# A change to a kernel

A Trainium2 kernel in raw Bass. Each change is traced through the code before it is run; then its result is given, and at the end why.

## The inputs

From the reference program:

~~~python
kernel_name = 'mk_xattn_ffn_d2_seqx_r8_64a6a6'
~~~

The reference program's inputs, by name, type and shape:

~~~text
x: float32 [4, 512, 128]
ctx_1024: float32 [4, 32, 128]
mask_BxS2_bf1: bool [4, 32]
L0_xattn_Wq: float32 [128, 128]
L0_xattn_bq: float32 [128]
L0_xattn_Wk: float32 [128, 128]
L0_xattn_bk: float32 [128]
L0_xattn_Wv: float32 [128, 128]
L0_xattn_bv: float32 [128]
L0_xattn_Wo: float32 [128, 128]
L0_xattn_bo: float32 [128]
L0_ffn_router_w: float32 [8, 128]
L0_ffn_w1: float32 [8, 128, 512]
L0_ffn_w2: float32 [8, 512, 128]
L1_xattn_Wq: float32 [128, 128]
L1_xattn_bq: float32 [128]
L1_xattn_Wk: float32 [128, 128]
L1_xattn_bk: float32 [128]
L1_xattn_Wv: float32 [128, 128]
L1_xattn_bv: float32 [128]
L1_xattn_Wo: float32 [128, 128]
L1_xattn_bo: float32 [128]
L1_ffn_router_w: float32 [128, 8]
L1_ffn_router_b: float32 [8]
L1_ffn_w1: float32 [8, 128, 1024]
L1_ffn_b1: float32 [8, 1024]
L1_ffn_w2: float32 [8, 512, 128]
L1_ffn_b2: float32 [8, 128]
~~~

## The kernel

This version passes the check below. Parts that the changes do not touch are left out, as marked.

~~~python
from contextlib import ExitStack
import numpy as np
import concourse.bass as bass
from concourse import mybir
from concourse.alu_op_type import AluOpType as ALU
ACT = mybir.ActivationFunctionType
F32 = mybir.dt.float32
F16 = mybir.dt.float16
BF16 = mybir.dt.bfloat16
I32 = mybir.dt.int32
U8 = mybir.dt.uint8
AX = mybir.AxisListType.X
P = 128
BATCH, SEQ, DIM = 4, 512, 128
KEYS, HEADS = 32, 16
HD = DIM // HEADS
TOKENS = BATCH * SEQ
TILES = TOKENS // P
GROUP = SEQ // P
GROUPS = TILES // GROUP
GW = GROUP * P
EXPERTS = 8
HID = 512
CH = HID // P
HK = HEADS * KEYS
HPC = P // KEYS
VW = HPC * (HD + 1)
BLOCK = 4
EPS = 1e-5
# ... lines 30 to 38 stand in the diff
    eng.wait_ge(sem, count + CREDIT)
def free(eng, sem, count):
# ... lines 41 to 61 stand in the diff
            if 0 <= step - lag < n:
                emit(step - lag)
def positive(eng, sem, count):
    if count > 0:
        eng.wait_ge(sem, count)
def build(nc, a, out):
    ctx = ExitStack()
    with ctx:
        def sb(name, shape, dt=F32):
            return ctx.enter_context(nc.sbuf_tensor(name, shape, dt))
        def sem(name):
            return ctx.enter_context(nc.semaphore(name))
        def cols(t, i, w=P):
            return t[:, bass.ds(i * w, w)]
        xn_dram = nc.dram_tensor("xn_rows", [TOKENS, DIM], F32, kind="Internal").ap()
        xx_dram = nc.dram_tensor("xn_x_rows", [TOKENS, 2 * DIM], F32, kind="Internal").ap()
        y_dram = nc.dram_tensor("expert_rows", [2 * TOKENS, DIM], F32, kind="Internal").ap()
        b1_dram = nc.dram_tensor("b1_parts", [3, EXPERTS * 2 * HID], BF16, kind="Internal").ap()
        b2_dram = nc.dram_tensor("b2_parts", [3, EXPERTS * DIM], BF16, kind="Internal").ap()
# ... lines 81 to 85 left out
        before = sb("before", [P, P], F16)
# ... lines 87 to 90 left out
        tile_no = sb("tile_no", [P, MAXT])
# ... lines 92 to 105 left out
        for L in range(2):
# ... lines 107 to 125 left out
        NB1, NB2 = EXPERTS * 2 * HID // P, EXPERTS * DIM // P
        bias_in = sb("bias_in", [P, NB1 + NB2])
        bias_left = sb("bias_left", [P, 2, NB1 + NB2])
        bias_parts = sb("bias_parts", [P, 3, NB1 + NB2], BF16)
        b1 = sb("b1", [3, EXPERTS * 2 * HID], BF16)
        b2 = sb("b2", [3, EXPERTS * DIM], BF16)
# ... lines 132 to 135 left out
        vareps, rstd, mr, nbias = (sb(n, [P, TILES]) for n in ("vareps", "rstd", "mr", "nbias"))
        vareps2, rstd2, mr2, nbias2 = (sb(n, [P, TILES]) for n in ("vareps2", "rstd2", "mr2", "nbias2"))
        xn = sb("xn", [P, 2 * GW])
# ... lines 139 to 159 left out
        cmp = sb("cmp", [P, EXPERTS * TILES])
        etile = sb("etile", [P, 4, EXPERTS])
        cmpj = sb("cmpj", [P, MAXT * EXPERTS])
        etabf = sb("etabf", [P, MAXT])
        etab = [sb("etab0", [P, MAXT], I32), sb("etab1", [P, MAXT], I32)]
        gate = [sb("gate0", [P, TILES]), sb("gate1", [P, TILES])]
        slotf = sb("slotf", [P, 2 * TILES])
        slot = [sb("slots_0", [P, 2 * TILES], I32), sb("slots_1", [P, 2 * TILES], I32)]
        slot_r = sb("slot_r", [P, 2 * TILES], I32)
        slot_j = sb("slot_j", [P, 2 * TILES], I32)
        rowf = sb("rowf", [P, 2 * TILES])
        colf = sb("colf", [P, 2 * TILES])
# ... lines 172 to 181 stand in the diff
        xkeep = sb("xkeep", [P, BLOCK * DIM])
        yout = xb
        psA = ctx.enter_context(nc.psum_tensor("psA", [P, 4 * 512], F32))
        psB = ctx.enter_context(nc.psum_tensor("psB", [P, 2 * 512], F32))
        psX = ctx.enter_context(nc.psum_tensor("psX", [P, 512], F32))
        psL = ctx.enter_context(nc.psum_tensor("psL", [P, 512], F32))
        def ps_scores(r):
            return psA[:, r * 512:r * 512 + HK]
        def ps_probsT(r):
            return psA[:, (2 + r) * 512:(2 + r) * 512 + HK]
# ... lines 192 to 198 stand in the diff
            "in_x0", "in_x1", "in_ctx", "in_w0", "in_w1", "in_b0", "in_small"))
        in_e0, in_e1, in_bias, parts_out, parts_in = map(sem, (
            "in_e0", "in_e1", "in_bias", "parts_out", "parts_in"))
        consts, zeroed = sem("consts"), sem("zeroed")
        ps_set, sb_set = sem("ps_set"), sem("sb_set")
        kT_ready, rep_ready = sem("kT_ready"), sem("rep_ready")
        mask_ready, kbd_ready = sem("mask_ready"), [sem("kbd0_ready"), sem("kbd1_ready")]
        vaug_ready = [sem("vaug0_ready"), sem("vaug1_ready")]
# ... lines 207 to 213 stand in the diff
        names = ["q_ps", "qT", "s_ps", "mx", "sh", "p", "pT_ps", "pT", "o_ps", "rs", "o", "oT_ps", "oT", "y_ps",
                 "x1", "xb", "stat2", "mv2", "veps2", "rstd2", "mr2", "nb2"]
        A = {n: sem(n) for n in names}
        landed = sem("landed")
        fnames = ["idx", "idx2", "keep", "T_ps", "xT", "h_ps", "act", "hid", "hT_ps", "hT", "y_ps", "y"]
# ... lines 219 to 225 stand in the diff
            "gpsimd": ("xb", "veps2", "rstd2", "mr2", "nb2"),
            "scalar": ("qT", "p", "pT", "oT"),
            "tensor": ("q_ps", "s_ps", "pT_ps", "o_ps", "oT_ps", "y_ps"),
            "vector": ("mx", "sh", "rs", "o", "x1", "stat2", "mv2"),
        }
        expert_makers = {
            "gpsimd": (("idx", "idx2"), ("idx", "idx2")), "tensor": (("T_ps", "h_ps", "hT_ps", "y_ps"),) * 2,
            "scalar": (("xT", "hid", "y"), ("xT", "act", "hT", "keep")), "vector": (("hT",), ("hid", "y")),
        }
        def give_credit(eng, name):
            for n in makers[name]:
                eng.sem_inc(A[n], CREDIT)
            for L in range(2):
                for n in expert_makers[name][L]:
                    eng.sem_inc(F[L][n], CREDIT)
        block = ctx.enter_context(nc.Block())
        @block.sync
        def _(sp):
            sp.sem_inc(landed, CREDIT)
            xr = a["x"].rearrange("b (t p) d -> p (b t) d", p=P)
            xv = x[:, :].rearrange("p (t d) -> p t d", d=DIM)
            sp.dma_start(ctx_sb[:, :], a["ctx_1024"].rearrange("b s d -> (b s) d")).then_inc(in_ctx, 16)
            sp.dma_start(xv[:, 0:GROUP, :], xr[:, 0:GROUP, :]).then_inc(in_x0, 16)
            for t, n in ((wk, "Wk"), (wv, "Wv"), (wq, "Wq"), (wo, "Wo")):
                sp.dma_start(t[0][:, :], a[f"L0_xattn_{n}"]).then_inc(in_w0, 16)
            sp.dma_start(xv[:, GROUP:, :], xr[:, GROUP:, :]).then_inc(in_x1, 16)
            for k, n in enumerate(("Wq", "Wk", "Wv", "Wo")):
                sp.dma_start(wload[:, k * DIM:(k + 1) * DIM], a[f"L1_xattn_{n}"]).then_inc(in_w1, 16)
            sp.dma_start(rw_in[:, :], a["L0_ffn_router_w"]).then_inc(in_w1, 16)
            sp.dma_start(bias_in[:, 0:NB1], a["L1_ffn_b1"].rearrange("e (q n) -> (e q) n", n=NB1)).then_inc(in_bias, 16)
            sp.dma_start(bias_in[:, NB1:], a["L1_ffn_b2"].rearrange("e (q n) -> (e q) n", n=NB2)).then_inc(in_bias, 16)
            for L, s_in in ((0, in_e0), (1, in_e1)):
                n1 = HID * (L + 1)
                sp.dma_start(w1[L][:, :].rearrange("p (e n) -> p e n", n=n1),
                             a[f"L{L}_ffn_w1"].rearrange("e c n -> c e n")).then_inc(s_in, 16)
                sp.dma_start(w2[L][:, :].rearrange("p (k d) -> p k d", d=DIM),
                             a[f"L{L}_ffn_w2"].rearrange("e (c p) d -> p (e c) d", p=P)).then_inc(s_in, 16)
# ... lines 263 to 290 stand in the diff
                pipelined(sp, SLOT_TILES[L], [(0, landed_rows)])
        @block.gpsimd
        def _(pool):
            give_credit(pool, "gpsimd")
# ... lines 295 to 298 left out
            pool.memset(carry[:, :], 1.0).then_inc(zeroed, 1)
            pool.memset(ones16[:, :], 1.0).then_inc(consts, 1)
            pool.memset(onesb[:, :], 1.0).then_inc(consts, 1)
            pool.memset(ones8[:, :], 1.0).then_inc(consts, 1)
# ... lines 303 to 308 stand in the diff
            for m, n, w in ((headmask, HEADS, HD), (groupmask, HPC, KEYS)):
                pool.affine_select(out=m[:, :], in_=m[:, :], compare_op=ALU.is_ge, fill=0.0, base=0,
                                   pattern=[[-w, n]], channel_multiplier=1).then_inc(zeroed, 1)
            pool.wait_ge(zeroed, 7)
            for m, n, w in ((headmask, HEADS, HD), (groupmask, HPC, KEYS)):
                pool.affine_select(out=m[:, :], in_=m[:, :], compare_op=ALU.is_ge, fill=0.0, base=w - 1,
                                   pattern=[[w, n]], channel_multiplier=-1).then_inc(consts, 1)
            pool.affine_select(out=before[:, :], in_=before[:, :], compare_op=ALU.is_gt, fill=0.0, base=0,
                               pattern=[[1, P]], channel_multiplier=-1).then_inc(consts, 1)
            pool.affine_select(out=carry[:, :], in_=carry[:, :], compare_op=ALU.not_equal, fill=0.0, base=0,
                               pattern=[[0, EXPERTS], [1, TILES]], channel_multiplier=0).then_inc(consts, 1)
            for t, pat, base, cm in (
                    (iota_row, [[1, P]], 0, 0), (iota_tiles, [[1, MAXT]], 0, 0), (tile_no, [[1, MAXT]], 0, 0),
                    (prefer, [[-1, EXPERTS]], EXPERTS, 0), (steps128, [[P, TILES]], 0, 0),
                    (token1[:, 0:TILES], [[P, TILES]], 1, 1), (token1[:, TILES:], [[-P, TILES]], -1, -1)):
                pool.iota(t[:, :], pat, base=base, channel_multiplier=cm,
                          allow_small_or_imprecise_dtypes=True).then_inc(consts, 1)
            def spread_keys(L, first):
                for b in range(first, BATCH):
                    pool.tensor_tensor(kbd[L][:, b * HK:(b + 1) * HK].rearrange("p (h k) -> p h k", h=HEADS),
                                       kT[L][:, b * KEYS:(b + 1) * KEYS].unsqueeze(1).to_broadcast([P, HEADS, KEYS]),
                                       headmask[:, :].unsqueeze(2).to_broadcast([P, HEADS, KEYS]),
                                       ALU.mult).then_inc(kbd_ready[L], 1)
            links = [0]
            def link(ins):
                links[0] += 1
                ins.then_inc(pchain, 1)
                pool.wait_ge(pchain, links[0])
            for L in range(2):
                D, N0 = A, L * TILES
                def norm_terms(g):
                    c = slice(g * GROUP, (g + 1) * GROUP)
                    m = mv[:, :].rearrange("p (t k) -> p k t", k=2)
                    pool.wait_ge(mv_ready, N0 + GROUP * (g + 1))
# ... lines 343 to 345 left out
                    pool.tensor_tensor(nbias[:, c], mr[:, c], minus_one[:, :].to_broadcast([P, GROUP]), ALU.mult
                                       ).then_inc(nb_ready, 1)
# ... lines 348 to 351 left out
                def norm_terms2(i, u, g):
# ... lines 353 to 361 left out
                    pool.tensor_tensor(rstd2[:, c], vareps2[:, c], minus_half[:, :].to_broadcast([P, GROUP]), ALU.pow
                                       ).then_inc(D["rstd2"], 1)
                    ready(pool, D["rstd2"], G0 + g + 1)
                    pool.tensor_tensor(mr2[:, c], m[:, 0, :], rstd2[:, c], ALU.mult).then_inc(D["mr2"], 1)
                    ready(pool, D["mr2"], G0 + g + 1)
                    pool.tensor_tensor(nbias2[:, c], mr2[:, c], minus_one[:, :].to_broadcast([P, GROUP]), ALU.mult
                                       ).then_inc(D["nb2"], 1)
# ... lines 369 to 373 left out
                pool.wait_ge(mv_ready, N0 + TILES)
# ... lines 375 to 377 left out
                if L == 0:
# ... lines 379 to 381 left out
                    pool.tensor_scalar(maskrow[0:1, :].rearrange("p (b h k) -> p b h k", b=BATCH, h=HEADS),
                                       maskf[0:1, :].rearrange("p (b k) -> p b k", b=BATCH).unsqueeze(2)
                                       .to_broadcast([1, BATCH, HEADS, KEYS]),
                                       -1.0, -FILL, ALU.add, ALU.mult).then_inc(mrow_ready, 1)
                NT = SLOT_TILES[L]
                pool.wait_ge(R[L]["index"], 1)
                for u in range(2):
                    pool.wait_ge(stored[u], 16 * 2 * (L + 1))
                if L == 1:
# ... lines 391 to 419 stand in the diff
        @block.scalar
        def _(act):
            def row(ap):
                return ap.rearrange("(a n) -> a n", a=1).partition_broadcast(P).rearrange("p a n -> p (a n)")
# ... lines 424 to 434 left out
            for L in range(2):
                D, N0 = A, L * TILES
                def normalise(n, rs, nb):
                    def emit(g):
                        if n % 2 == 0:
                            act.wait_ge(nb_ready, L * GROUPS + g + 1)
                        else:
                            ready(act, D["nb2"], L * GROUPS + g + 1)
# ... lines 443 to 453 stand in the diff
                        act.wait_ge(xT_ps, GROUPS * n + g + 1)
                        act.activation(xT[:, g * GW:(g + 1) * GW], ps_group[g % 2], ACT.Copy).then_inc(xT_ready, 1)
                    return emit
                def evac_q(i, u, g):
                    r = u % 2
                    ready(act, D["q_ps"], N0 + i + 1)
                    free(act, D["s_ps"], N0 + i - 1)
                    act.activation(qT[:, r * P:(r + 1) * P], ps_q, ACT.Identity, bias=bq[L][:, 0:1]).then_inc(D["qT"], 1)
                def exp(i, u, g):
                    r = u % 2
                    ready(act, D["sh"], N0 + i + 1)
                    free(act, D["pT_ps"], N0 + i - 1)
                    act.activation(probs[:, r * HK:(r + 1) * HK], shifted[:, r * HK:(r + 1) * HK], ACT.Exp,
                                   scale=SCALE).then_inc(D["p"], 1)
                def evac_p(i, u, g):
                    r = u % 2
                    ready(act, D["pT_ps"], N0 + i + 1)
                    free(act, D["o_ps"], N0 + i - 1)
                    act.activation(probsT[:, r * HK:(r + 1) * HK], ps_probsT(r), ACT.Copy
                                   ).then_inc(D["pT"], 1)
                def evac_o(i, u, g):
                    r = u % 2
                    ready(act, D["oT_ps"], N0 + i + 1)
                    free(act, D["y_ps"], N0 + i - 1)
                    act.activation(headsT[:, r * P:(r + 1) * P], ps_oT, ACT.Copy).then_inc(D["oT"], 1)
# ... lines 479 to 486 stand in the diff
                NT = SLOT_TILES[L]
                E = F[L]
                def gelu(j, u, g):
                    r = u % 2
                    ready(act, E["h_ps"], j + 1)
                    free(act, E["hT_ps"], j - 1)
                    act.activation(hid[:, r * HID:(r + 1) * HID], psA[:, r * 512:r * 512 + HID], ACT.Gelu
                                   ).then_inc(E["hid"], 1)
                def sigmoid(j, u, g):
                    r = u % 2
                    ready(act, E["h_ps"], j + 1)
                    free(act, E["hid"], j - 1)
                    act.activation(sig[:, r * HID:(r + 1) * HID], psA[:, (2 * r + 1) * 512:(2 * r + 2) * 512],
# ... lines 500 to 511 left out
                def keep_x(j, u, g):
                    act.wait_ge(gathered[L][u], 16 * (g + 1))
# ... lines 514 to 527 left out
        def _(dve):
            give_credit(dve, "vector")
            links = [0]
            def link(ins):
                links[0] += 1
                ins.then_inc(vchain, 1)
                dve.wait_ge(vchain, links[0])
            V = nc.vector
            evac = [0]
            def setup_evac(make):
                bank = setup_banks[evac[0] % 8]
                evac[0] += 1
                dve.wait_ge(ps_set, evac[0])
                make(bank).then_inc(sb_set, 1)
            def setup_keys_values(L):
                setup_evac(lambda ps: V.tensor_scalar(kT[L][:, :], ps, bk[L][:, 0:1], None, ALU.add))
                if L == 1:
                    dve.wait_ge(sb_set, evac[0])
                    dve.wait_ge(mask_ready, 1)
                    link(V.tensor_tensor(kT[1][:, :], kT[1][:, :], maskf[:, :], ALU.mult))
                    dve.sem_inc(kT_ready, 1)
                else:
                    dve.wait_ge(sb_set, evac[0])
                    dve.sem_inc(kT_ready, 1)
                    V.tensor_tensor(kbd[L][:, 0:HK].rearrange("p (h k) -> p h k", h=HEADS),
                                    kT[L][:, 0:KEYS].unsqueeze(1).to_broadcast([P, HEADS, KEYS]),
                                    headmask[:, :].unsqueeze(2).to_broadcast([P, HEADS, KEYS]),
                                    ALU.mult).then_inc(kbd_ready[L], 1)
                for b in range(BATCH):
                    setup_evac(lambda ps: V.tensor_tensor(vrows[:, b * DIM:(b + 1) * DIM], ps, bv[L][:, :], ALU.add))
                dve.wait_ge(sb_set, evac[0])
                va = vaug[L][:, :].rearrange("p (b h d) -> p b h d", b=BATCH, h=HEADS)
                for b in range(BATCH):
                    vc = va[:, b].rearrange("p (c h) d -> p c h d", c=CH)
                    vr = vrows[:, b * DIM:(b + 1) * DIM].rearrange("p (c h d) -> p c h d", c=CH, h=HPC)
                    V.tensor_tensor(vc[:, :, :, 0:HD], vr,
                                    groupmask[:, :].unsqueeze(1).unsqueeze(3).to_broadcast([P, CH, HPC, HD]),
                                    ALU.mult).then_inc(vaug_ready[L], 1)
                    V.tensor_copy(vc[:, :, :, HD], groupmask[:, :].unsqueeze(1).to_broadcast([P, CH, HPC])
                                  ).then_inc(vaug_ready[L], 1)
            def setup_layer1():
                dve.wait_ge(in_small, 16 * 7)
                for k, t in enumerate((wq, wk, wv, wo)):
                    setup_evac(lambda ps: V.tensor_copy(t[1][:, :], ps))
                setup_keys_values(1)
                dve.wait_ge(in_bias, 32)
                left = bias_in[:, :]
                for k in range(3):
                    link(V.tensor_copy(bias_parts[:, k, :], left))
                    if k < 2:
                        link(V.tensor_tensor(bias_left[:, k, :], left, bias_parts[:, k, :], ALU.subtract))
                        left = bias_left[:, k, :]
                dve.sem_inc(parts_ready, 1)
            def stats(L, g):
                tiles = range(g * GROUP, (g + 1) * GROUP)
                if L == 1:
                    dve.wait_ge(y_in[g % 2], 32 * (g // 2 + 1))
                    for k in range(2):
                        for t, i in enumerate(tiles):
                            xi = x[:, i * DIM:(i + 1) * DIM]
                            if k == 1:
                                dve.wait_ge(x_half, i + 1)
                            V.scalar_tensor_tensor(xi, ybuf[:, (((g % 2) * 2 + k) * GROUP + t) * DIM:
                                                            (((g % 2) * 2 + k) * GROUP + t + 1) * DIM],
                                                   gate[k][:, i:i + 1], xi, ALU.mult, ALU.add
                                                   ).then_inc((x_half, x_mixed)[k], 1)
                    dve.wait_ge(x_mixed, (g + 1) * GROUP)
                else:
                    dve.wait_ge(in_x0 if g == 0 else in_x1, 16)
                for i in tiles:
                    V.bn_stats(bst[:, 6 * i:6 * i + 6], x[:, i * DIM:(i + 1) * DIM]).then_inc(stat, 1)
# ... lines 599 to 604 stand in the diff
                          ctxT[:, :].rearrange("p (b k) -> p b k", b=BATCH).unsqueeze(2)
                          .to_broadcast([P, BATCH, HPC, KEYS])).then_inc(rep_ready, 1)
            stats(0, 0)
            dve.wait_ge(in_b0, 16 * 4)
            setup_keys_values(0)
# ... lines 610 to 617 stand in the diff
                    ready(dve, D["s_ps"], N0 + i + 1)
                    V.tensor_reduce(mx[:, r * HEADS:(r + 1) * HEADS], sc, axis=AX, op=ALU.max).then_inc(D["mx"], 1)
                    ready(dve, D["mx"], N0 + i + 1)
                    free(dve, D["p"], N0 + i - 1)
                    V.tensor_tensor(shifted[:, r * HK:(r + 1) * HK].rearrange("p (h k) -> p h k", h=HEADS), sc,
                                    mx[:, r * HEADS:(r + 1) * HEADS].unsqueeze(2).to_broadcast([P, HEADS, KEYS]),
                                    ALU.subtract).then_inc(D["sh"], 1)
                def normalise(i, u, g):
                    r = u % 2
                    po = ps_out.rearrange("p (h d) -> p h d", h=HEADS)
                    ready(dve, D["o_ps"], N0 + i + 1)
                    V.reciprocal(rsum[:, r * HEADS:(r + 1) * HEADS], po[:, :, HD]).then_inc(D["rs"], 1)
                    ready(dve, D["rs"], N0 + i + 1)
                    free(dve, D["oT_ps"], N0 + i - 1)
                    V.tensor_tensor(heads_out[:, r * DIM:(r + 1) * DIM].rearrange("p (h d) -> p h d", h=HEADS),
                                    po[:, :, 0:HD],
                                    rsum[:, r * HEADS:(r + 1) * HEADS].unsqueeze(2).to_broadcast([P, HEADS, HD]),
                                    ALU.mult).then_inc(D["o"], 1)
                def add(i, u, g):
                    ready(dve, D["y_ps"], N0 + i + 1)
                    ready(dve, D["xb"], N0 + i + 1)
                    V.tensor_tensor(cols(x, i), ps_y, xb[:, u * DIM:(u + 1) * DIM], ALU.add).then_inc(D["x1"], 1)
                    ready(dve, D["x1"], N0 + i + 1)
                    if u == 0:
                        free(dve, D["mr2"], L * GROUPS + g)
                    settle(dve, waited["vector"])
                    V.bn_stats(bst2[:, 6 * u:6 * u + 6], cols(x, i)).then_inc(D["stat2"], 1)
# ... lines 645 to 651 stand in the diff
                    return t.rearrange("p (t e) -> p t e", e=EXPERTS)
                def et(t):
                    return t.rearrange("p (e t) -> p e t", t=TILES)
                def over_e(t):
                    return t.unsqueeze(2).to_broadcast([P, TILES, EXPERTS])
                SUM, RM = red[:, 0, :], red[:, 1, :]
                dve.wait_ge(logit, N0 + TILES)
                if L == 0:
                    link(V.tensor_copy(lg[:, :], psL[:, 0:TE]))
                else:
                    link(V.tensor_tensor(te(lg[:, :]), te(psL[:, 0:TE]),
                                         rb[:, :].unsqueeze(1).to_broadcast([P, TILES, EXPERTS]), ALU.add))
# ... lines 664 to 677 left out
                dve.sem_inc(R[L]["onehot"], 1)
                if K == 2:
                    V.tensor_tensor(tmp[:, 0:TILES], tops[1], tops[0], ALU.subtract).then_inc(R[L]["gap"], 1)
                    dve.wait_ge(R[L]["exp"], 1)
# ... lines 682 to 684 left out
                dve.wait_ge(R[L]["prefix"], 1)
                link(V.tensor_copy(et(tot[:, :]), psL[:, 256:256 + TE].rearrange("p (t e) -> p e t", e=EXPERTS)))
                link(V.tensor_tensor_scan(incl[:, :], carry[:, :], tot[:, :], 0.0, ALU.mult, ALU.add))
                count = et(incl[:, :])[:, :, TILES - 1]
                link(V.tensor_tensor(et(cmp[:, :]), count.unsqueeze(2).to_broadcast([P, EXPERTS, TILES]),
                                     steps128[:, :].unsqueeze(1).to_broadcast([P, EXPERTS, TILES]), ALU.is_gt))
                ntile, upto, base = (etile[:, k, :] for k in range(3))
# ... lines 692 to 699 left out
                for k in range(K):
                    link(V.tensor_tensor(tmp[:, :], slotmat[:, :], oh[k][:, :], ALU.mult))
                    link(V.tensor_reduce(slotf[:, k * TILES:(k + 1) * TILES], te(tmp[:, :]), axis=AX, op=ALU.add))
# ... lines 703 to 708 left out
                col3 = colhot[:, 0:KT * NT].rearrange("p (q j) -> p q j", j=NT)
                link(V.tensor_tensor(col3, iota_tiles[:, 0:NT].unsqueeze(1).to_broadcast([P, KT, NT]),
                                     colf[:, 0:KT].unsqueeze(2).to_broadcast([P, KT, NT]), ALU.is_equal))
                link(V.tensor_tensor(col3, col3, token1[:, 0:KT].unsqueeze(2).to_broadcast([P, KT, NT]), ALU.mult))
# ... lines 713 to 736 stand in the diff
                    ready(dve, E["hT_ps"], j + 1)
                    free(dve, E["y_ps"], j - 1)
                    V.tensor_copy(hidT[:, r * HID:(r + 1) * HID], psB[:, r * 512:r * 512 + HID]
                                  ).then_inc(E["hT"], 1)
                def glu(j, u, g):
                    r = u % 2
                    ready(dve, E["act"], j + 1)
                    free(dve, E["hT_ps"], j - 1)
                    V.tensor_tensor(hid[:, r * HID:(r + 1) * HID], psA[:, 2 * r * 512:2 * r * 512 + HID],
                                    sig[:, r * HID:(r + 1) * HID], ALU.mult).then_inc(E["hid"], 1)
                def residual(j, u, g):
# ... lines 748 to 751 left out
                    V.tensor_tensor(yout[:, u * DIM:(u + 1) * DIM], psL[:, 0:DIM],
                                    xkeep[:, u * DIM:(u + 1) * DIM], ALU.add).then_inc(E["y"], 1)
# ... lines 754 to 758 left out
        def _(pe):
# ... lines 760 to 762 left out
            def setup(emit):
# ... lines 764 to 766 left out
                emit(setup_banks[n % 8]).then_inc(ps_set, 1)
                done[0] += 1
            def setup_keys_values(L):
                setup(lambda d: T.matmul(d, wk[L][:, :], ctxT[:, :], start=True, stop=True))
                for b in range(BATCH):
                    setup(lambda d: T.matmul(d, ctxrep[:, b * P:(b + 1) * P], wv[L][:, :], start=True, stop=True))
            def setup_layer1():
                for k in range(4):
                    setup(lambda d: T.transpose(d, wload[:, k * DIM:(k + 1) * DIM], ident[:, :]))
                pe.wait_ge(sb_set, done[0])
                setup_keys_values(1)
                pe.wait_ge(sb_set, done[0])
            pe.wait_ge(consts, CONSTS)
            pe.wait_ge(in_ctx, 16)
# ... lines 781 to 786 left out
            setup(lambda d: T.transpose(d[:, 0:EXPERTS], rw_in[:, :], ident[0:EXPERTS, 0:EXPERTS]))
            pe.wait_ge(sb_set, done[0])
            for L in range(2):
                D, N0 = A, L * TILES
                def transpose_x(n):
# ... lines 792 to 798 stand in the diff
                        last.then_inc(xT_ps, 1)
                    return emit
                def logits(g):
                    pe.wait_ge(xT_ready, GROUPS * (2 * L + 1) + g + 1)
                    for i in range(g * GROUP, (g + 1) * GROUP):
                        T.matmul(psL[:, i * EXPERTS:(i + 1) * EXPERTS], xT[:, i * P:(i + 1) * P], rw[L][:, :],
                                 start=True, stop=True).then_inc(logit, 1)
                def queries(i, u, g):
                    free(pe, D["qT"], N0 + i)
# ... lines 808 to 824 left out
                def values(i, u, g):
                    r = u % 2
                    ready(pe, D["pT"], N0 + i + 1)
                    free(pe, D["o"], N0 + i)
                    for c in range(CH):
                        last = T.matmul(ps_out[:, c * VW:(c + 1) * VW],
                                        probsT[:, r * HK + c * P:r * HK + (c + 1) * P],
                                        vaug[L][:, bass.ds(g * CH * VW + c * VW, VW)], start=True, stop=True)
                    last.then_inc(D["o_ps"], 1)
                def transpose_o(i, u, g):
                    r = u % 2
                    ready(pe, D["o"], N0 + i + 1)
                    free(pe, D["x1"], N0 + i)
                    T.transpose(ps_oT, heads_out[:, r * DIM:(r + 1) * DIM], ident[:, :]).then_inc(D["oT_ps"], 1)
                def project(i, u, g):
# ... lines 840 to 854 stand in the diff
                T.matmul(psL[:, 256:256 + TE], ones16[:, :], oh16[:, :], start=True, stop=True
                         ).then_inc(R[L]["prefix"], 1)
                KT = TOPK[L] * TILES
                for q in range(KT):
                    pe.wait_ge(R[L]["hots"], q + 1)
                    last = T.matmul(psL[:, 384:384 + NT], rowhot[:, q * P:(q + 1) * P],
                                    colhot[:, q * NT:(q + 1) * NT], start=q == 0, stop=q == KT - 1)
# ... lines 862 to 870 stand in the diff
                W = (L + 1) * DIM
                def transpose_rows(j, u, g):
                    r = u % 2
                    pe.wait_ge(gathered[L][u], 16 * (g + 1))
                    free(pe, E["xT"], j)
                    T.transpose(ps_xT, rows[:, u * W:u * W + DIM], ident[:, :]).then_inc(E["T_ps"], 1)
                def up(j, u, g):
                    r = u % 2
                    e = pe.value_load(etab[L][0:1, bass.ds(j, 1)], min_val=0, max_val=EXPERTS - 1)
                    ready(pe, E["xT"], j + 1)
                    free(pe, E["hid"], j - 1)
                    for k in range(L + 1):
                        dst = psA[:, ((L + 1) * r + k) * 512:((L + 1) * r + k) * 512 + HID]
# ... lines 884 to 897 left out
                def down(j, u, g):
# ... lines 899 to 902 left out
                    dst = psL[:, 0:DIM]
# ... lines 904 to 930 left out
~~~

## The check

Each version is built for the chip and then run in the instruction-level simulator with its race detector on. The run must end, and the outputs must be finite and agree with the reference within bounds. A version can fail by a data race, a semaphore race, a deadlock, NaN or inf, wrong values, a read of memory that it has not written, or a refusal by the build. The simulator fills memory that was never written with NaN and refuses most reads of bytes that still belong to an earlier tile.

## Change 1, to the kernel above

~~~diff
--- before.py
+++ after.py
@@ -30,9 +30,10 @@
 SCALE = float(HD) ** -0.5
 FILL = -1e8 / SCALE
 TOPK = (2, 1)
-CONSTS = 18
+CONSTS = 22
 SLOT_TILES = tuple(k * TILES + EXPERTS - 1 for k in TOPK)
 MAXT = max(SLOT_TILES)
+MAXI = -(-MAXT // 4) * 4
 DMA = 16
 CREDIT = BLOCK
 def ready(eng, sem, count):
@@ -41,21 +42,23 @@
     eng.wait_ge(sem, count + CREDIT)
 def settle(eng, sem):
     eng.sem_inc(sem, 1)
-def pipelined(eng, n, stages):
+def pipelined(eng, n, stages, block=BLOCK, tail=None):
     most = max(lag for lag, _ in stages)
-    assert most <= BLOCK
-    def block(b, steps):
-        for s in range(steps):
+    assert most <= block
+    def steps(b, count):
+        for s in range(count):
             for lag, emit in stages:
-                item = b * BLOCK + (s - lag)
+                item = b * block + (s - lag)
                 if isinstance(item, int) and not 0 <= item < n:
                     continue
-                emit(item, (s - lag) % BLOCK, b + (s - lag) // BLOCK)
-    block(0, BLOCK)
-    full = n // BLOCK
+                emit(item, (s - lag) % block, b + (s - lag) // block)
+            if tail and isinstance(b, int) and b * block + s >= n:
+                tail(b * block + s - n)
+    steps(0, block)
+    full = n // block
     with eng.Fori(1, full) as b:
-        block(b, BLOCK)
-    block(full, n - full * BLOCK + most)
+        steps(b, block)
+    steps(full, n - full * block + most)
 def skewed(n, stages):
     for step in range(n + max(lag for lag, _ in stages)):
         for lag, emit in stages:
@@ -172,10 +175,10 @@
         rowhot = xT[:, :].bitcast(F16)
         colhot = sb("colhot", [P, 2 * TILES * MAXT], F16)
         tabf = sb("tabf", [P, 3 * MAXT])
-        gidx = [sb("gidx0", [P, MAXT], I32), sb("gidx1", [P, MAXT], I32)]
-        sidx = [sb("sidx0", [P, MAXT], I32), sb("sidx1", [P, MAXT], I32)]
-        idx_ring = sb("idx_ring", [P, BLOCK], I32)
-        idx2_ring = sb("idx2_ring", [P, BLOCK], I32)
+        gidx = [sb("gidx0", [P, MAXI], I32), sb("gidx1", [P, MAXI], I32)]
+        sidx = [sb("sidx0", [P, MAXI], I32), sb("sidx1", [P, MAXI], I32)]
+        idx_ring = sb("idx_ring", [P, 2 * BLOCK], I32)
+        idx2_ring = sb("idx2_ring", [P, 2 * BLOCK], I32)
         rows = sb("rows", [P, BLOCK * 2 * DIM])
         slotsT = sb("slotsT", [P, 2 * P])
         sig, hid, hidT = shifted, probs, probsT
@@ -192,7 +195,7 @@
         ps_out = psB[:, 0:CH * VW]
         ps_oT, ps_y = psB[:, 512:512 + P], psB[:, 512 + P:512 + P + DIM]
         ps_xT, ps_q = psX[:, 0:P], psX[:, 0:P]
-        ps_group = [psA[:, 2 * 512:3 * 512], psA[:, 3 * 512:4 * 512]]
+        ps_group = [psA[:, 0:512], psA[:, 512:2 * 512]]
         setup_banks = [psA[:, k * 512:k * 512 + P] for k in range(4)] + [psB[:, 0:P], psB[:, 512:512 + P],
                                                                          psX[:, 0:P], psL[:, 0:P]]
         in_x0, in_x1, in_ctx, in_w0, in_w1, in_b0, in_small = map(sem, (
@@ -207,7 +210,8 @@
         parts_ready, mrow_ready = sem("parts_ready"), sem("mrow_ready")
         vchain = sem("vchain")
         stat, mv_ready, pchain = sem("stat"), sem("mv_ready"), sem("pchain")
-        nb_ready, xn_ready, xT_ps, xT_ready = sem("nb_ready"), sem("xn_ready"), sem("xT_ps"), sem("xT_ready")
+        nb_ready, xT_ps, xT_ready = sem("nb_ready"), sem("xT_ps"), sem("xT_ready")
+        xn_ready = [sem("xn_ready_act"), sem("xn_ready_dve")]
         logit, x_mixed, x_half = sem("logit"), sem("x_mixed"), sem("x_half")
         y_in = [sem("y_in0"), sem("y_in1")]
         stored, stored_x = [sem("stored0"), sem("stored1")], sem("stored_x")
@@ -219,7 +223,7 @@
         F = [{n: sem(f"f_{n}_{L}") for n in fnames} for L in range(2)]
         gathered = [[sem(f"gathered{L}_{u}") for u in range(BLOCK)] for L in range(2)]
         written = [[sem(f"written{L}_{u}") for u in range(BLOCK)] for L in range(2)]
-        R = [{n: sem(f"r_{n}_{L}") for n in ("gap", "exp", "onehot", "prefix", "hots", "table", "index")}
+        R = [{n: sem(f"r_{n}_{L}") for n in ("gap", "exp", "onehot", "prefix", "hots", "table", "index", "experts", "sindex")}
              for L in range(2)]
         waited = {n: sem(f"waited_{n}") for n in ("gpsimd", "vector")}
         makers = {
@@ -263,28 +267,29 @@
             y_rows = y_dram.rearrange("(k g t p) d -> p k g t d", p=P, t=GROUP, g=GROUPS)
             for L in range(2):
                 if L == 1:
+                    sp.wait_ge(vaug_ready[1], 2 * BATCH)
                     for g in range(GROUPS):
                         positive(sp, x_mixed, GROUP * (g - 1))
                         for k in range(2):
                             sp.dma_start(ybuf[:, ((g % 2) * 2 + k) * GW:((g % 2) * 2 + k + 1) * GW]
                                          .rearrange("p (t d) -> p t d", d=DIM), y_rows[:, k, g]).then_inc(y_in[g % 2], 16)
+                    sp.wait_ge(parts_ready, 1)
+                    sp.dma_start(b1_dram.rearrange("k (p n) -> p k n", p=P), bias_parts[:, :, 0:NB1]).then_inc(parts_out, 16)
+                    sp.dma_start(b2_dram.rearrange("k (p n) -> p k n", p=P), bias_parts[:, :, NB1:]).then_inc(parts_out, 16)
+                    sp.wait_ge(parts_out, 32)
+                    sp.dma_start(b1[:, :], b1_dram).then_inc(parts_in, 16)
+                    sp.dma_start(b2[:, :], b2_dram).then_inc(parts_in, 16)
                     for g in range(GROUPS):
                         ready(sp, A["x1"], TILES + GROUP * (g + 1))
                         sp.dma_start(xx_dram[g * GW:(g + 1) * GW, DIM:].rearrange("(t p) d -> p t d", p=P),
                                      xv[:, g * GROUP:(g + 1) * GROUP, :]).then_inc(stored_x, 16)
                 dst = xn_dram if L == 0 else xx_dram[:, 0:DIM]
                 for g in range(GROUPS):
-                    sp.wait_ge(xn_ready, TILES * (2 * L + 1) + GROUP * (g + 1))
+                    for h in range(2):
+                        sp.wait_ge(xn_ready[h], (TILES * (2 * L + 1) + GROUP * (g + 1)) // 2)
                     sp.dma_start(dst[g * GW:(g + 1) * GW, :].rearrange("(t p) d -> p t d", p=P),
                                  xn[:, (g % 2) * GW:(g % 2 + 1) * GW].rearrange("p (t d) -> p t d", d=DIM)
                                  ).then_inc(stored[g % 2], 16)
-                if L == 0:
-                    sp.wait_ge(parts_ready, 1)
-                    sp.dma_start(b1_dram.rearrange("k (p n) -> p k n", p=P), bias_parts[:, :, 0:NB1]).then_inc(parts_out, 16)
-                    sp.dma_start(b2_dram.rearrange("k (p n) -> p k n", p=P), bias_parts[:, :, NB1:]).then_inc(parts_out, 16)
-                    sp.wait_ge(parts_out, 32)
-                    sp.dma_start(b1[:, :], b1_dram).then_inc(parts_in, 16)
-                    sp.dma_start(b2[:, :], b2_dram).then_inc(parts_in, 16)
                 def landed_rows(j, u, g):
                     sp.wait_ge(written[L][u], 16 * (g + 1))
                     sp.sem_inc(landed, 1)
@@ -303,6 +308,8 @@
             pool.memset(minus_half[:, :], -0.5).then_inc(consts, 1)
             pool.memset(eps[:, :], EPS).then_inc(consts, 1)
             pool.memset(minus_one[:, :], -1.0).then_inc(consts, 1)
+            for t in (*gidx, *sidx):
+                pool.memset(t[:, :], 0).then_inc(consts, 1)
             pool.wait_ge(zeroed, 5)
             pool.affine_select(out=ident[:, :], in_=ident[:, :], compare_op=ALU.not_equal, fill=1.0, base=0,
                                pattern=[[-1, P]], channel_multiplier=1).then_inc(consts, 1)
@@ -391,29 +398,36 @@
                     pool.wait_ge(stored_x, 16 * GROUPS)
                 W = (L + 1) * DIM
                 src = xn_dram if L == 0 else xx_dram
+                def fetch(name, ring, table, j, u, g):
+                    if u % 4 == 0:
+                        pool.tensor_copy(ring[:, u:u + 4], table[:, bass.ds(j, 4)]).then_inc(F[L][name], 1)
+                    return 2 * g + u // 4 + 1
                 def gather(j, u, g):
+                    v = u % BLOCK
                     free(pool, F[L]["T_ps"], j + 1 - BLOCK)
                     if L == 1:
                         free(pool, F[L]["keep"], j + 1 - BLOCK)
-                    pool.tensor_copy(idx_ring[:, u:u + 1], gidx[L][:, bass.ds(j, 1)]).then_inc(F[L]["idx"], 1)
-                    ready(pool, F[L]["idx"], j + 1)
+                    fetched = fetch("idx", idx_ring, gidx[L], j, u, g)
+                    ready(pool, F[L]["idx"], fetched)
                     settle(pool, waited["gpsimd"])
-                    pool.indirect_dma_start(rows[:, u * W:(u + 1) * W], None, src,
+                    pool.indirect_dma_start(rows[:, v * W:(v + 1) * W], None, src,
                                             bass.IndirectOffsetOnAxis(ap=idx_ring[:, u:u + 1], axis=0)
-                                            ).then_inc(gathered[L][u], 16)
-                last_row = pool.to_reg(TOKENS - 1)
+                                            ).then_inc(gathered[L][v], 16)
                 dst, rows_out = (y_dram, 2 * TOKENS) if L == 0 else (out_rows, TOKENS)
                 last_row = pool.to_reg(rows_out - 1)
                 def scatter(j, u, g):
+                    v = u % BLOCK
+                    if isinstance(j, int) and j == 0:
+                        pool.wait_ge(R[L]["sindex"], 1)
                     ready(pool, F[L]["y"], j + 1)
-                    pool.tensor_copy(idx2_ring[:, u:u + 1], sidx[L][:, bass.ds(j, 1)]).then_inc(F[L]["idx2"], 1)
-                    ready(pool, F[L]["idx2"], j + 1)
+                    fetched = fetch("idx2", idx2_ring, sidx[L], j, u, g)
+                    ready(pool, F[L]["idx2"], fetched)
                     settle(pool, waited["gpsimd"])
                     pool.indirect_dma_start(dst, bass.IndirectOffsetOnAxis(ap=idx2_ring[:, u:u + 1], axis=0),
-                                            yout[:, u * DIM:(u + 1) * DIM], None,
+                                            yout[:, v * DIM:(v + 1) * DIM], None,
                                             bounds_check=last_row, oob_is_err=False
-                                            ).then_inc(written[L][u], 16)
-                pipelined(pool, NT, [(0, gather), (4, scatter)])
+                                            ).then_inc(written[L][v], 16)
+                pipelined(pool, NT, [(0, gather), (6, scatter)], block=2 * BLOCK)
                 if L == 0:
                     pool.wait_ge(kT_ready, 2)
                     spread_keys(1, 0)
@@ -443,11 +457,11 @@
                         positive(act, xT_ps, GROUPS * n + g - 1)
                         if g >= 2 and n % 2:
                             act.wait_ge(stored[g % 2], 16 * (2 * L + g // 2))
-                        for t in range(GROUP):
+                        for t in range(GROUP // 2):
                             i = g * GROUP + t
                             act.activation(xn[:, ((g % 2) * GROUP + t) * P:((g % 2) * GROUP + t + 1) * P],
                                            x[:, i * DIM:(i + 1) * DIM], ACT.Identity, bias=nb[:, i:i + 1],
-                                           scale=rs[:, i:i + 1]).then_inc(xn_ready, 1)
+                                           scale=rs[:, i:i + 1]).then_inc(xn_ready[0], 1)
                     return emit
                 def evac_x(n):
                     def emit(g):
@@ -479,8 +493,13 @@
                 skewed(GROUPS, [(0, normalise(2 * L, rstd, nbias)), (1, evac_x(2 * L))])
                 if L == 0:
                     act.wait_ge(in_b0, 16 * 4)
-                pipelined(act, TILES, [(4, evac_o), (0, evac_q), (1, exp), (2, evac_p)])
-                skewed(GROUPS, [(0, normalise(2 * L + 1, rstd2, nbias2)), (1, evac_x(2 * L + 1))])
+                norm, evac = normalise(2 * L + 1, rstd2, nbias2), evac_x(2 * L + 1)
+                def normalise_rest(k):
+                    norm(k)
+                    if k:
+                        evac(k - 1)
+                pipelined(act, TILES, [(4, evac_o), (0, evac_q), (1, exp), (2, evac_p)], tail=normalise_rest)
+                evac(GROUPS - 1)
                 if L == 0:
                     act.wait_ge(R[L]["gap"], 1)
                     act.activation(gexp[:, :], tmp[:, 0:TILES], ACT.Exp).then_inc(R[L]["exp"], 1)
@@ -599,6 +618,22 @@
                 dve.wait_ge(stat, L * TILES + (g + 1) * GROUP)
                 for i in tiles:
                     V.bn_aggr(mv[:, 2 * i:2 * i + 2], bst[:, 6 * i:6 * i + 6]).then_inc(mv_ready, 1)
+            def normalise_half(n, rs, nb):
+                def emit(g):
+                    L = n // 2
+                    if n % 2 == 0:
+                        dve.wait_ge(nb_ready, L * GROUPS + g + 1)
+                    else:
+                        ready(dve, A["nb2"], L * GROUPS + g + 1)
+                    positive(dve, xT_ps, GROUPS * n + g - 1)
+                    if g >= 2 and n % 2:
+                        dve.wait_ge(stored[g % 2], 16 * (2 * L + g // 2))
+                    for t in range(GROUP // 2, GROUP):
+                        i = g * GROUP + t
+                        V.tensor_scalar(xn[:, ((g % 2) * GROUP + t) * P:((g % 2) * GROUP + t + 1) * P],
+                                        x[:, i * DIM:(i + 1) * DIM], rs[:, i:i + 1], nb[:, i:i + 1],
+                                        ALU.mult, ALU.add).then_inc(xn_ready[1], 1)
+                return emit
             setup_evac(lambda ps: V.tensor_copy(ctxT[:, :], ps))
             dve.wait_ge(sb_set, 1)
             V.tensor_copy(ctxrep[:, :].rearrange("p (b r k) -> p b r k", b=BATCH, r=HPC),
@@ -610,8 +645,15 @@
             setup_evac(lambda ps: V.tensor_copy(rw[0][:, :], ps[:, 0:EXPERTS]))
             for L in range(2):
                 D, N0 = A, L * TILES
-                for g in range(1 - L, GROUPS):
-                    stats(L, g)
+                if L == 1:
+                    setup_layer1()
+                half = normalise_half(2 * L, rstd, nbias)
+                for g in range(GROUPS):
+                    if L or g:
+                        stats(L, g)
+                    if g:
+                        half(g - 1)
+                half(GROUPS - 1)
                 def shift(i, u, g):
                     r = u % 2
                     sc = ps_scores(r).rearrange("p (h k) -> p h k", h=HEADS)
@@ -645,7 +687,8 @@
                     ready(dve, D["stat2"], N0 + i + 1)
                     settle(dve, waited["vector"])
                     V.bn_aggr(mv2[:, 2 * u:2 * u + 2], bst2[:, 6 * u:6 * u + 6]).then_inc(D["mv2"], 1)
-                pipelined(dve, TILES, [(1, shift), (3, normalise), (4, add)])
+                pipelined(dve, TILES, [(1, shift), (3, normalise), (4, add)],
+                          tail=normalise_half(2 * L + 1, rstd2, nbias2))
                 K = TOPK[L]
                 NT = SLOT_TILES[L]
                 def te(t):
@@ -713,24 +756,24 @@
                 for q in range(KT):
                     V.tensor_scalar(rowhot[:, q * P:(q + 1) * P], iota_row[:, :], rowf[:, q:q + 1], None,
                                     ALU.is_equal).then_inc(R[L]["hots"], 1)
-                cj = cmpj[:, 0:NT * EXPERTS].rearrange("p (j e) -> p j e", e=EXPERTS)
-                link(V.tensor_tensor(cj, upto.unsqueeze(1).to_broadcast([P, NT, EXPERTS]),
-                                     tile_no[:, 0:NT].unsqueeze(2).to_broadcast([P, NT, EXPERTS]), ALU.is_le))
-                link(V.tensor_reduce(etabf[:, 0:NT], cj, axis=AX, op=ALU.add))
-                link(V.tensor_scalar(etab[L][:, 0:NT], etabf[:, 0:NT], float(EXPERTS - 1), None, ALU.min))
                 rows_out = K * TOKENS
                 dve.wait_ge(R[L]["table"], 1)
                 tab, mag, pad = (tabf[:, k * MAXT:k * MAXT + NT] for k in range(3))
                 link(V.tensor_copy(tab, psL[:, 384:384 + NT]))
                 link(V.scalar_tensor_tensor(mag, tab, -1.0, tab, ALU.mult, ALU.max))
                 link(V.tensor_scalar(gidx[L][:, 0:NT], mag, -1.0, 0.0, ALU.add, ALU.max))
+                dve.sem_inc(R[L]["index"], 1)
+                cj = cmpj[:, 0:NT * EXPERTS].rearrange("p (j e) -> p j e", e=EXPERTS)
+                link(V.tensor_tensor(cj, upto.unsqueeze(1).to_broadcast([P, NT, EXPERTS]),
+                                     tile_no[:, 0:NT].unsqueeze(2).to_broadcast([P, NT, EXPERTS]), ALU.is_le))
+                link(V.tensor_reduce(etabf[:, 0:NT], cj, axis=AX, op=ALU.add))
+                link(V.tensor_scalar(etab[L][:, 0:NT], etabf[:, 0:NT], float(EXPERTS - 1), None, ALU.min))
+                dve.sem_inc(R[L]["experts"], 1)
                 link(V.tensor_scalar(pad, tab, 0.0, 2.0 * rows_out, ALU.is_equal, ALU.mult))
                 link(V.scalar_tensor_tensor(pad, mag, -1.0, pad, ALU.add, ALU.add))
                 link(V.tensor_scalar(tab, tab, 0.0, float(TOKENS), ALU.is_lt, ALU.mult))
                 link(V.tensor_tensor(sidx[L][:, 0:NT], tab, pad, ALU.add))
-                dve.sem_inc(R[L]["index"], 1)
-                if L == 0:
-                    setup_layer1()
+                dve.sem_inc(R[L]["sindex"], 1)
                 E = F[L]
                 def evac_h(j, u, g):
                     r = u % 2
@@ -792,7 +835,7 @@
                     def emit(g):
                         positive(pe, xT_ready, GROUPS * n + g - 1)
                         for t in range(GROUP):
-                            pe.wait_ge(xn_ready, TILES * n + GROUP * g + t + 1)
+                            pe.wait_ge(xn_ready[t // 2], (TILES * n + GROUP * g) // 2 + t % 2 + 1)
                             last = T.transpose(ps_group[g % 2][:, t * P:(t + 1) * P],
                                                xn[:, ((g % 2) * GROUP + t) * P:((g % 2) * GROUP + t + 1) * P],
                                                ident[:, :])
@@ -840,15 +883,26 @@
                     r = u % 2
                     ready(pe, D["oT"], N0 + i + 1)
                     T.matmul(ps_y, headsT[:, r * P:(r + 1) * P], wo[L][:, :], start=True, stop=True).then_inc(D["y_ps"], 1)
+                if L == 1:
+                    setup_layer1()
                 skewed(GROUPS, [(0, transpose_x(2 * L))])
                 pe.wait_ge(xT_ready, GROUPS * (2 * L + 1))
                 pe.wait_ge(kbd_ready[L], BATCH)
                 pe.wait_ge(vaug_ready[L], 2 * BATCH)
                 if L == 1:
                     pe.wait_ge(mrow_ready, 1)
+                transpose = transpose_x(2 * L + 1)
+                def transpose_rest(k):
+                    if k == 1:
+                        ready(pe, D["sh"], N0 + TILES)
+                    if k >= 1:
+                        transpose(k - 1)
+                    if k >= 2:
+                        logits(k - 2)
                 pipelined(pe, TILES, [(1, scores), (4, transpose_o), (3, values), (0, queries), (2, transpose_p),
-                                      (4, project)])
-                skewed(GROUPS, [(0, transpose_x(2 * L + 1)), (1, logits)])
+                                      (4, project)], tail=transpose_rest)
+                transpose_rest(GROUPS)
+                logits(GROUPS - 1)
                 NT = SLOT_TILES[L]
                 pe.wait_ge(R[L]["onehot"], 1)
                 T.matmul(psL[:, 128:128 + TE], before[:, :], oh16[:, :], start=True, stop=True)
@@ -862,9 +916,7 @@
                 last.then_inc(R[L]["table"], 1)
                 E = F[L]
                 H = (L + 1) * HID
-                pe.wait_ge(R[L]["index"], 1)
-                if L == 0:
-                    setup_layer1()
+                pe.wait_ge(R[L]["experts"], 1)
                 pe.wait_ge((in_e0, in_e1)[L], 32)
                 if L == 1:
                     pe.wait_ge(parts_in, 32)
~~~

### Trace

1. The hunks, in diff order.
- `CONSTS` goes 18→22, and `MAXI` is added.
- `pipelined` gains `block` and `tail`.
- `gidx`/`sidx` widen to `MAXI`, and the index rings to 8 columns.
- `ps_group` moves from psA banks 2,3 to banks 0,1.
- `xn_ready` splits in two, and `experts` and `sindex` are added.
- SP: a `vaug_ready[1]` wait is added, and the bias round trip moves to L=1.
- Pool: four memsets, fetches of four indices, scatter lag 6.
- ACT and DVE each normalise half the tiles, with a tail inside attention.
- DVE: `setup_layer1` moves to the start of L=1, and the experts table follows the index.
- PE: `setup_layer1` moves to the start of L=1, the tail holds transposes and logits, and the `index` wait becomes `experts`.

2. Constants. `for t in (*gidx, *sidx)` makes four increments, and 18+4=22. `SLOT_TILES` is (39, 23), so MAXT=39 and MAXI=40. A fetch at j=36 reads columns 36..39, and one at j=20 reads 20..23. Both are inside 40, and the memset wrote the columns past NT.

3. Fetch counts. With block 8, j=0 gives g=0,u=0 and count 1. j=12 gives g=1,u=4 and count 4. j=36 gives g=4,u=4 and count 10. Each equals j//4+1, the number of copies made. Does the copy at j=8 overwrite offsets that a gather still reads? `free(pool, F[L]["T_ps"], j + 1 - BLOCK)` asks for T_ps item 4, whose transpose waited for its gather; gathers 0..3 were transposed earlier in PE order. Closed. The scatter ring at j=8 follows `ready(pool, F[L]["y"], j + 1)`. The guard by which ACT waits on `landed` before reusing a yout slot is left out.

4. Does lag 6 close a cycle? Reusing yout for item i needs scatter(i-4), emitted at pool step i+2 after gather(i+2). That gather needs T_ps(i-2). Transposes are ahead of y, so the printed waits show no cycle. `sindex` is waited for at literal j=0 in the prologue. DVE raises it without waiting for expert work. Closed.

5. xn counts. A pass gives 8 increments per semaphore. At n=1, g=0, SP waits (16+4)//2=10 on each, which is 8+2. PE at g=3,t=3 waits on semaphore 1 for (16+12)//2+1+1=16, the last one. The DVE operands are SBUF fp32 with [P,1] scalars, which is legal. Reuse of an xn half is guarded by xT_ps and `stored` on both engines.

6. Attention tail, n=16, block 4, full=4. The final steps are s=0..3 and tail k=0..3.
- k=0: ACT and DVE write xn group 0; PE does nothing.
- k=1: PE issues its items, waits for sh of all 16, then transposes group 0 into bank 0. Both score banks have then been read by `shift`. ACT's `evac(0)` waits xT_ps ≥ 5, which this raises.
- k=2: DVE `half(2)` needs xT_ps ≥ 5, already on its way from PE k=1. PE `logits(0)` needs xT_ready 5, given by ACT at k=1.
- k=3: group 2 is transposed. DVE finishes `add(15)` before `half(3)`, so nb2 for group 3 can arrive.
- After it, `transpose_rest(4)` handles group 3, and the last logits follow.
No cycle appears. `evac(0)` overwrites xT only after PE has passed every query read of it, since queries precede that transpose and MATMULs complete in program order.

7. SP at L=1. It waits for `vaug_ready[1]`, raised by the DVE setup, and then loads y groups with x_mixed waits of 4 and 8, which DVE meets in `stats`. `parts_ready` was raised earlier. PE needs parts_in only at the L=1 experts. Closed against deadlock.

8. PE `setup_layer1` at its new place. Formerly it followed `pe.wait_ge(R[L]["index"], 1)` and preceded the layer-0 experts. Now it follows those experts. Which bank comes first? DVE's evacuations before it are ctxT (1), kT (1), four value rows (4) and rw[0] (1), together seven. The next index is 7, and `setup_banks[7]` is `psL[:, 0:P]`. PE pairs by the same count, so transposed L1 Wq goes to psL columns 0..127.

9. Who else holds those columns? The layer-0 `down` has `dst = psL[:, 0:DIM]`, the same bytes. Its result is evacuated by ACT: `expert_makers` gives scalar `("xT", "hid", "y")` for layer 0. For the last tile, j=38, PE finishes `down(38)`, y_ps rises, and ACT reads psL into yout. PE then leaves the expert pipeline and enters L=1, where the first thing printed is `if L == 1: setup_layer1()`.

10. Can anything between them wait for y item 38? Within `down` the natural wait covers the previous tile; that body and the end of the expert section are left out. `setup` has three lines left out. A bank-reuse wait on sb_set at n=7 could speak only of setup evacuations, of which seven were already waited for by `pe.wait_ge(sb_set, done[0])`; sb_set says nothing of ACT's read. The transpose's input `wload` was loaded long before, so it imposes no delay. DVE's evacuation waits on ps_set, later than PE's write, and does not hold PE back. The Pool, SP and `kT_ready` waits are also downstream.

11. Did the old place need this? There, the index wait proved DVE had finished psL columns 384 onward, and no expert y existed. In the old L=1 start, PE waited for layer-1 xn, which depends on y_in and so on all scatters and on y 38. The move puts PSUM writes before that wait, so both protections are gone.

12. The other setup banks. `down(38)` needs hT(38), which followed gelu(38) and the read of psB, so psA, psB and psX have been drained by the time it issues. Only psL is exposed. The Trainium skill's PSUM page says TensorE writing while ScalarE reads one bank × quadrant collides and that the hardware does not arbitrate. PE writes landing in issue order orders nothing against ACT.

13. Remaining places. The experts table is signalled before `value_load`, and the table bank is read before `index`, which DVE raises before `experts`; PE overwrites psL only after that. Closed.

14. Weighing. The only fault found is PE's first layer-1 setup transpose into psL while ACT may still be reading the last layer-0 expert output there. It occurs at a fixed place, and no printed line orders the two. A wait in the omitted end of the expert section could still close it. The forecast is a data race on psL.

Verdict before the run: it fails with a data race (chance of passing: 27 in 100).

### Result

The version failed with a data race.

~~~text
PsumBankConflict: PSUM bank conflict (core 0): Activation READ(psL) and the earlier PE WRITE(psL) both use PSUM bank 7, partitions 0-31, and nothing orders them: the earlier instruction is PE instruction #672 and engine Activation is only synchronized with PE instructions through #671.
Prior Instruction I-4099 :  PE Matmult out=[dt.float32@psL_set:[[512, 128], [1, 128]]] in=[dt.float32@ident_set:[[128, 128], [1, 128]], dt.float32@ybuf_set:[[2048, 128], [1, 128]]] start_tensor_calc=True stop_tensor_calc=True is_transpose=True tile_size=(128, 128) tile_position=(0, 0)  update:S[ps_set]++1
Current Instruction I-1407 : ACT Activation wait:S[landed]>=39 out=[dt.float32@xb_set+256:[[512, 128], [1, 128]]] in=[dt.float32@psL_set:[[512, 128], [1, 128]], 0, 1, 0] func=ActivationFunctionType.Copy  update:S[f_y_0]++1
~~~

## Trying a fix

Steps 8 to 10 found this: PE #672, I-4099, writes setup index 7 to `psL`, bank 7, while ACT's I-1407 (`f_y_0`) still reads `down(38)` there. PE must wait for layer 0's 39th `y` before `setup_layer1`.

~~~diff
--- before.py
+++ after.py
@@ -885,4 +885,5 @@
                     T.matmul(ps_y, headsT[:, r * P:(r + 1) * P], wo[L][:, :], start=True, stop=True).then_inc(D["y_ps"], 1)
                 if L == 1:
+                    ready(pe, F[0]["y"], SLOT_TILES[0])
                     setup_layer1()
                 skewed(GROUPS, [(0, transpose_x(2 * L))])
~~~

The wait asks `f_y_0` for 39 + `CREDIT` = 43, its final value, so every ACT read of `psL` in layer 0 precedes the setup transpose. The last `y` needs scatters already fed by earlier experts, and no later PE work, so no cycle is expected. DVE's reads of the setup banks follow through `ps_set`. The remaining risk is layer 1, which the failed run had not reached: its new tail and the moved bias round trip. Chance of passing: 84 in 100.

The patched version deadlocked.

~~~text
DeadlockException: Deadlock detected!
simulate(): machine quiescent with 18 timeline(s) still parked — deadlock:
  core 0 I-140: parked on SemWait { wait: SyncWait { sync_type: semaphore, id: 156, ant_name: Some("x1"), wait_mode: sem_ge_imm, wait_value: Some(36), wait_reg: None }, receive_overhead_ns: 0 }
  core 0 I-1567: parked on SemWait { wait: SyncWait { sync_type: semaphore, id: 139, ant_name: Some("stored0"), wait_mode: sem_ge_imm, wait_value: Some(48), wait_reg: None }, receive_overhead_ns: 8 }
  core 0 I-1568: parked on DeviceAcquire { device: Engine { engine: Activation, component: WAIT_STAGE }, role: OTHER, parts: DeviceParts { mask: 65535, mode: 0 } }
  core 0 I-1570: parked on DeviceAcquire { device: Engine { engine: Activation, component: WAIT_STAGE }, role: OTHER, parts: DeviceParts { mask: 65535, mode: 0 } }
[cut]
~~~

### A second try, on top of the first

The first fault is gone: no conflict on `psL` is reported, and a deadlock that it hid now shows. The message is cut. I-140 waits for `x1` at 36, which is `CREDIT` plus 32: SP's `ready(sp, A["x1"], TILES + GROUP * (g + 1))` at g=3. I-1567, with Activation instructions behind it, waits for `stored0` at 48, which is 16 * (2 + 1): `norm(2)` of layer 1, now in the attention tail at k=2. DVE's `half` tail makes the same wait at k=2, before `add(15)` at k=3. That add gives the last `x1`, yet SP reaches its first layer-1 `xn` store only after all four `x1` groups. SP must store `xn` group 0 sooner, so interleaving the two store loops by group breaks the cycle and keeps the tail.

~~~diff
--- before.py
+++ after.py
@@ -280,10 +280,10 @@
                     sp.dma_start(b1[:, :], b1_dram).then_inc(parts_in, 16)
                     sp.dma_start(b2[:, :], b2_dram).then_inc(parts_in, 16)
-                    for g in range(GROUPS):
+                dst = xn_dram if L == 0 else xx_dram[:, 0:DIM]
+                for g in range(GROUPS):
+                    if L == 1:
                         ready(sp, A["x1"], TILES + GROUP * (g + 1))
                         sp.dma_start(xx_dram[g * GW:(g + 1) * GW, DIM:].rearrange("(t p) d -> p t d", p=P),
                                      xv[:, g * GROUP:(g + 1) * GROUP, :]).then_inc(stored_x, 16)
-                dst = xn_dram if L == 0 else xx_dram[:, 0:DIM]
-                for g in range(GROUPS):
                     for h in range(2):
                         sp.wait_ge(xn_ready[h], (TILES * (2 * L + 1) + GROUP * (g + 1)) // 2)
~~~

SP now needs only `x1` group 0 and `xn` group 0, both available by k=0, before raising `stored0` to 48; group 1 serves `stored1` at k=3 likewise. DVE can then pass k=2 and issue `add(15)`. Group 2's store follows both engines' waits through `xn_ready`, so its increment cannot race them. `stored_x` still totals 64. The layer-1 routing and experts remain unrun, with a possible third fault in left-out lines. Chance of passing: 86 in 100.

The patched version passed the check.

The run confirms that the pair on `psL` is ordered and that layer 1 now completes; the patched version was not run on a chip. The patch cures both faults. It gives up the overlap of PE's layer-1 setup with ACT's last layer-0 expert read, and SP's early `x` stores of later groups. Placing the `x1` loop after the `xn` loop would also break the cycle.

## Why change 1 failed

The rule that decides the first fault is in the message: two engines use one bank and quadrant and nothing orders them; the Trainium skill's PSUM page says that two engines there at once collide, and that nothing arbitrates. A chip could lose data too. Before the change, PE ran `setup_layer1()` ahead of the layer-0 experts, when `down` had written nothing to those columns.

The second fault has another rule: an engine must not wait for a store while the store's issuer, before issuing it, waits for work that is still behind that wait, or that depends on work behind it. Before the change, `normalise(2 * L + 1, ...)` ran on ACT after its whole attention loop, and DVE normalised no tiles. SP's waits for all `x1` could therefore end whatever `stored` stood at. The change put half the tiles into ACT's attention tail and half into DVE's, groups 0 to 2 ahead of `evac_o(15)` and `add(15)`, and left the order of SP's two loops as it was.

The trace in hindsight. Steps 8 to 11 decided the first failure: index 7 gives `psL`, and no printed wait covers ACT's read of tile 38. The runs bear them out.

Step 6 is false: "No cycle appears". It checked `xT_ps` and `nb2` but not `stored` at n=3, g=2. Layer 0 gives `stored[0]` 32, and the wait needs a third store.

Step 7 is false: "Closed against deadlock". It checked `x_mixed` but not SP's `x1` waits.

Step 10 rested on left-out lines of `setup` and the expert section; the first message settles that no wait there orders the pair. Step 3 left the `yout` guard open; the wait on `landed` in that message shows it.

To carry over. When a PE setup block moves behind another phase, work out which rotating banks it writes and see that each write is ordered after that phase's last reader of the bank. When normalisation moves into an attention tail, check each store wait against everything that the store's issuer waits for first: none of it may be behind that wait or depend on work behind it.
